# A change to a kernel

A Trainium2 kernel in raw Bass. Each change is traced through the code before it is run; then its result is given, and at the end why.

## The inputs

The reference program's inputs, by name, type and shape:

~~~text
L0_attn_x: float32 [32, 256, 128]
L0_attn_w_qkv: float32 [384, 128]
L0_attn_b_qkv: float32 [384]
L0_attn_w1_write: float32 [64, 128]
L0_attn_w2_write: float32 [64, 128]
L0_attn_w1_read: float32 [64, 128]
L0_attn_w2_read: float32 [64, 128]
L0_attn_w_out: float32 [128, 128]
L0_attn_b_out: float32 [128]
L0_attn_decay_logits: float32 [16]
L0_attn_bias_scale: float32 [16]
L0_ffn_Wg: float32 [128, 8]
L0_ffn_W1: float32 [8, 128, 256]
L0_ffn_W2: float32 [8, 128, 256]
L0_ffn_W3: float32 [8, 256, 128]
L0_c: float32 [32, 128]
L0_wmod: float32 [128, 768]
~~~

## The kernel

This version passes the check below. Parts that the changes do not touch are left out, as marked.

~~~python
import concourse.bass as bass
from concourse import mybir
from contextlib import ExitStack
fp32 = mybir.dt.float32
f32r = mybir.dt.float32r
bf16 = mybir.dt.bfloat16
i32 = mybir.dt.int32
u32 = mybir.dt.uint32
ALU = mybir.AluOpType
ACT = mybir.ActivationFunctionType
AX = mybir.AxisListType
P = 128
NB, T, D = 32, 256, 128
H, DH, PD = 16, 8, 4
NT = T // P
E, HF = 8, 256
# ... lines 17 to 33 left out
        self.sem, self.per = sem, per
def wait(eng, signal, batch, k=None):
    value = batch * signal.per + (signal.per if k is None else k)
    if not isinstance(value, int) or value > 0:
        eng.wait_ge(signal.sem, value)
def settle(eng, settled):
# ... lines 40 to 52 stand in the diff
    return slice(start, start + count) if isinstance(start, int) else bass.ds(start, count)
def one(batch):
    return span(batch, 1)
def live(batch):
    return not isinstance(batch, int) or 0 <= batch < NB
def before(n, b):
    bank, m = JOBS[n][4], n
    while True:
# ... lines 61 to 63 left out
        if JOBS[m][4] == bank and live(b + JOBS[m][3]):
# ... lines 65 to 67 left out
def iterations(engine, body):
    for b in range(-4, 4):
        body(b, b % 2)
    with engine.Fori(2, NB // 2 - 2) as i:
        body(i * 2, 0)
        body(i * 2 + 1, 1)
# ... lines 74 to 80 stand in the diff
        def sb(stack, name, shape, dt=fp32):
            return stack.enter_context(nc.sbuf_tensor(name, shape, dt))
        held = []
        def sem(name):
            held.append(nc.alloc_semaphore(name=name))
# ... lines 86 to 119 left out
        iota8 = a("iota8", [P, E])
# ... lines 121 to 132 left out
def setup(nc, stack, sem, sb, v):
    x, mod, ident = v["x"], v["mod"], v["ident"]
    w_proj, decay = v["w_proj"], v["decay"]
    with stack:
# ... lines 137 to 165 left out
        with nc.Block() as block:
# ... lines 167 to 177 left out
            def _(pool):
# ... lines 179 to 192 left out
                nc.gpsimd.tensor_copy(v["iota8"][:], e_i[:])
# ... lines 194 to 217 left out
                for n in range(2):
                    for kq, half in ((0, 1), (1, 0)):
                        main = v["kq_rows"][n][kq, 0:RAW0].rearrange("(s r) h t -> r h s t", s=NS)[DH:NM]
                        pool.dma_start(main.rearrange("r h s t -> (r h) s t")[:, :, half * P:half * P + P],
                                       zero_rows[0:6 * H].unsqueeze(1).broadcast_to([6 * H, NS, P])).then_inc(v["zeros_stored"], 16)
# ... lines 223 to 256 left out
            def _(act):
                act.dma_start(c_raw[:], v["c"]).then_inc(ld_c, 16)
                act.dma_start(wmod_sb[:], v["wmod"]).then_inc(ld_c, 16)
                act.dma_start(logit[:], v["decay_logits"].rearrange("(a n) -> a n", a=1).broadcast_to([P, H])).then_inc(ld_d, 16)
                act.dma_start(bscale[:], v["bias_scale"].rearrange("(a n) -> a n", a=1).broadcast_to([P, H])).then_inc(ld_v, 16)
                act.dma_start(bias_qkv[:], v["b_qkv"].rearrange("(a n) -> a n", a=1).broadcast_to([P, 3 * D])).then_inc(ld_v, 16)
# ... lines 263 to 280 left out
            def _(dve):
# ... lines 282 to 306 left out
                nc.vector.tensor_copy(log_rep[:], ez[:].unsqueeze(1).broadcast_to([P, 6, H])).then_inc(az_ok, 1)
# ... lines 308 to 328 left out
                nc.vector.tensor_tensor(gates, ga_abs[:], ga_two[:], ALU.mult).then_inc(gates_ok, 1)
                dve.wait_ge(gates_ok, 1)
                step(nc.vector.tensor_scalar(v["gate_bias"][:], mod[:, 2, :], bias_out[:], None, ALU.mult))
def attend(nc, whole, stack, sb, sem, signal, v):
# ... lines 333 to 337 left out
    with stack.enter_context(ExitStack()):
# ... lines 339 to 343 left out
        dim_part = a("dim_part", [P, 3, 2, T], bf16)
        dim_val = a("dim_val", [P, 2, T])
        dim_rest = a("dim_rest", [P, 2, T])
        line_part = a("line_part", [6 * H, 3, 3 * T], bf16)
        line_val = a("line_val", [6 * H, 3 * T])
# ... lines 349 to 352 left out
        square = a("square", [P, KT2, 6, H])
        line_tok = a("line_tok", [P, KT2, 6, H])
        norm_sq = a("norm_sq", [P, KT2, H])
        norm_half = a("norm_half", [P, KT2, H])
# ... lines 357 to 375 left out
        attnT = a("attnT", [P, T])
        yT = a("yT", [P, T])
        h2T = a("h2T", [P, T])
        lg = a("lg", [P, NT, E]); top = a("top", [P, NT, 8]); topi = a("topi", [P, NT, 8], u32)
        topf = a("topf", [P, NT, 8]); gap = a("gap", [P, NT]); egap = a("egap", [P, NT]); eg1 = a("eg1", [P, NT])
        hot = a("hot", [P, NT, 2, E]); hot_sum = a("hot_sum", [P, NT, E], bf16)
# ... lines 382 to 385 left out
        ps = lambda name, shape: stack.enter_context(nc.psum_tensor(name, shape, fp32))
# ... lines 387 to 390 left out
        bank = [ps(f"bank{n}", [P, 512]) for n in range(2)]
        ready = {j: signal("ready_" + j) for _, _, j, _, _ in JOBS}
        used = {j: signal("used_" + j) for _, _, j, _, _ in JOBS}
        sp_settled, dve_settled, pool_settled, init = sem("sp_settled"), sem("dve_settled"), sem("pool_settled"), sem("init")
# ... lines 395 to 397 left out
        outered, crossed, squares, sums, clamped = (signal(n) for n in ("outered", "crossed", "squares", "sums", "clamped"))
        logged, rooted, newton_step, line_turn = signal("logged"), signal("rooted"), signal("newton_step", 5), signal("line_turn")
        dim_high, dim_rested, dim_mid, dim_low = (signal(n) for n in ("dim_high", "dim_rested", "dim_mid", "dim_low"))
        line_decayed, line_high, line_rested, line_mid, line_low = (
            signal(n) for n in ("line_decayed", "line_high", "line_rested", "line_mid", "line_low"))
        dims_stored, lines_stored = signal("dims_stored", 16 * 6), signal("lines_stored", 16 * 12)
# ... lines 404 to 412 left out
        route_step = signal("route_step", 8)
        gapped, gap_exp, probs, hot_added, slots_ready, run_added = (
            signal(n) for n in ("gapped", "gap_exp", "probs", "hot_added", "slots_ready", "run_added"))
# ... lines 416 to 424 left out
        cross_all = flat[:, 0:14 * triple].rearrange("p (k x) -> p k x", k=2)[:, :, 0:6 * triple] \
# ... lines 426 to 428 left out
        with nc.Block() as block:
            @block.sync
            def _(sp):
                def hold(signal, batch, k=None):
                    wait(sp, signal, batch, k)
                    settle(sp, sp_settled)
                def mod_rows(jb, par):
                    hold(staged, jb - 2)
                    sp.dma_start(mod_row[par][:].rearrange("p m d -> p (m d)"),
                                 v["mod_rows"][one(jb), 0:2 * D].broadcast_to([P, 2 * D])).then_inc(mod_loaded[par].sem, 16)
                def slots(par, kq, rows):
                    if rows == "raw":
                        return kq_rows[par][kq, RAW0:TOP].rearrange("(s r) h t -> (r h) s t", s=NS)
                    main = kq_rows[par][kq, 0:RAW0].rearrange("(s r) h t -> r h s t", s=NS)
                    main = main[0:DH] if rows == "dims" else main[DH:NM]
                    return main.rearrange("r h s t -> (r h) s t")
                def spread(dst, parts, kq, done):
                    for s0, count, part in COMP_K if kq == 0 else COMP_Q:
                        src = parts[:, part:part + 1].broadcast_to([parts.shape[0], count, parts.shape[2]]) if kq == 0 else parts[:, 0:count]
                        sp.dma_start(dst[:, s0:s0 + count], src).then_inc(done, 16)
                def store_dims(jb, par):
                    hold(dim_low, jb)
                    for kq in range(2):
                        spread(slots(par, kq, "dims"), dim_part[:, :, kq], kq, dims_stored.sem)
                def store_lines(jb, par):
                    hold(line_low, jb)
                    for kq in range(2):
                        half = slice(kq * P, kq * P + P)
                        spread(slots(par, kq, "raw"), line_part[:, :, kq * T:(kq + 1) * T], kq, lines_stored.sem)
                        spread(slots(par, kq, "decayed")[:, :, half], line_part[:, :, 2 * T + kq * P:2 * T + (kq + 1) * P], kq, lines_stored.sem)
                def load_rows(jb, par, half):
                    heads = slice(8 * half, 8 * half + 8)
                    hold(dims_stored, jb)
                    hold(lines_stored, jb)
                    hold(sc_ready, jb - 2, 4 * half + 4)
                    hold(inc_ready, jb - 2, 4 * half + 4)
                    hold(pre_ready, jb - 1, 4 * half + 1)
                    done = rows_loaded[half].sem
                    sp.dma_start(KT[par][0:TOP, heads, :], kq_rows[par][0, :, heads, :]).then_inc(done, 16)
                    sp.dma_start(QF[par][0:RAW0, heads, :], kq_rows[par][1, 0:RAW0, heads, :]).then_inc(done, 16)
                    sp.dma_start(QI[par][RAW0:TOP, heads, :], kq_rows[par][1, RAW0:TOP, heads, :]).then_inc(done, 16)
                def load_peaks(jb, par, half):
                    hold(used[f"max{half}"], jb)
                    sp.dma_start(QF[par][TOP:TOP + 3, 8 * half:8 * half + 8, :], peakT[half][:]).then_inc(peak_loaded[half].sem, 16)
                def body(b, par):
                    if live(b + 1):
                        load_rows(b + 1, 1 - par, 1)
                    if live(b):
# ... lines 477 to 485 stand in the diff
                        store_dims(b + 3, 1 - par)
                sp.wait_ge(v["mod_stored"], 16)
                sp.wait_ge(v["zeros_stored"], 16 * 4)
                sp.wait_ge(init, 2)
                iterations(sp, body)
            @block.tensor
            def _(pe):
# ... lines 493 to 501 left out
                def scores(b, par, p):
# ... lines 503 to 505 left out
                    for n in range(2):
# ... lines 507 to 509 left out
                        last = nc.tensor.matmul(diagonal(sc, n), causal[:], identb[:].unsqueeze(1).broadcast_to([P, 2, P]),
                                                start=False, stop=True)
                    last.then_inc(sc_ready.sem, 1)
                def prescores(b, par, p):
                    if p % 4 == 0:
                        wait(pe, rows_loaded[p // 4], b)
                    wait(pe, maxed, b, p)
                    for n in range(2):
                        h = 2 * p + n
                        nc.tensor.matmul(pre[:, n, 0:P], QF[par][0:TOP, h, 0:P], KT[par][0:TOP, h, 0:P], start=True, stop=False)
                        nc.tensor.matmul(pre[:, n, P:3 * P], QF[par][0:TOP, h, P:T], KT[par][0:TOP, h, :], start=False, stop=False)
                        last = nc.tensor.matmul(diagonal(pre, n), identb[:], causal[:].unsqueeze(1).broadcast_to([P, 2, P]),
                                                start=False, stop=True)
                    last.then_inc(pre_ready.sem, 1)
                def values_out(b, par, p):
                    if p == 0:
                        wait(pe, used["v"], b)
# ... lines 527 to 537 left out
                def job(n, b, par):
# ... lines 539 to 542 left out
                    if (was := before(n, b)) is not None:
                        wait(pe, used[was[0]], was[1])
                    B = bank[bk]
                    if name == "norm":
                        wait(pe, normed, jb)
                        for t in range(NT):
                            last = nc.tensor.transpose(B[:, t * P:(t + 1) * P], xhat[:, t, :], ident[:])
                    elif name == "kq":
                        wait(pe, used["norm"], jb)
                        for n in range(2):
                            last = nc.tensor.matmul(B[:, n * T:(n + 1) * T], w_proj[:, n * D:(n + 1) * D], hT[par][:, 1:T + 1],
                                                    start=True, stop=True)
                    elif name[:-1] == "line" and name != "lineT":
                        t = int(name[-1])
                        wait(pe, used["norm"], jb)
                        nc.tensor.matmul(B[:, 64:256], hT[par][:, 1 + t * P:1 + (t + 1) * P], w_proj[:, 448:640], start=True, stop=True)
                        last = nc.tensor.matmul(B[:, 0:64], hT[par][:, t * P:(t + 1) * P], w_proj[:, 384:448], start=True, stop=True)
                    elif name == "lineT":
                        wait(pe, line_turn, jb)
                        for k in range(KT2):
                            last = nc.tensor.transpose(B[0:6 * H, k * P:(k + 1) * P], line_tok[:, k].rearrange("p c h -> p (c h)"),
                                                       ident[:])
                    elif name == "v":
                        wait(pe, used["norm"], jb)
                        for t in range(NT):
                            last = nc.tensor.matmul(B[:, t * P:(t + 1) * P], hT[par][:, 1 + t * P:1 + (t + 1) * P],
                                                    w_proj[:, 2 * D:3 * D], start=True, stop=True)
                    elif name[:-1] == "max":
                        half = int(name[-1])
                        wait(pe, peak_split, jb, half + 1)
                        for t in range(NT):
                            last = nc.tensor.matmul(B[0:24, t * P:(t + 1) * P], peak_part[half][:, t].rearrange("p c h -> p (c h)"),
                                                    identb[:], start=True, stop=True)
                    elif name[:-1] == "head":
                        wait(pe, head_out, jb, int(name[-1]) + 1)
                        for t in range(NT):
                            for quad in range(2):
                                last = nc.tensor.transpose(B[:, (2 * t + quad) * P:(2 * t + quad + 1) * P],
                                                           headT[:, quad * T + t * P:quad * T + (t + 1) * P], ident[:])
                    elif name == "attnT":
                        wait(pe, used["head1"], jb)
                        for t in range(NT):
                            last = nc.tensor.transpose(B[:, t * P:(t + 1) * P], attn[:, t, :], ident[:])
                    elif name == "out":
                        wait(pe, used["attnT"], jb)
                        last = nc.tensor.matmul(B[:, 0:T], w_outT[:], attnT[:], start=True, stop=True)
                    elif name == "res":
                        wait(pe, used["out"], jb)
                        for t in range(NT):
                            last = nc.tensor.transpose(B[:, t * P:(t + 1) * P], yT[:, t * P:(t + 1) * P], ident[:])
                    elif name == "norm2":
                        wait(pe, staged, jb)
                        for t in range(NT):
                            last = nc.tensor.transpose(B[:, t * P:(t + 1) * P], stage[par][:, t, 0, 0:D], ident[:])
                    elif name == "rank":
                        wait(pe, hot_added, jb)
                        wait(pe, run_added, jb - 1)
                        nc.tensor.matmul(B[:, 0:NT * E], trib[:], hot_sum[:].rearrange("p t e -> p (t e)"),
                                         start=True, stop=False)
                        nc.tensor.matmul(B[:, E:2 * E], onesb[:], hot_sum[:, 0, :], start=False, stop=False)
                        last = nc.tensor.matmul(B[:, 0:NT * E].rearrange("p (t e) -> p t e", t=NT), onesb[:],
                                                run[:].unsqueeze(1).broadcast_to([P, NT, E]), start=False, stop=True)
                    elif name == "route":
                        wait(pe, used["norm2"], jb)
                        for t in range(NT):
                            last = nc.tensor.matmul(B[:, t * E:(t + 1) * E], h2T[:, t * P:(t + 1) * P], v["wg_sb"][:],
                                                    start=True, stop=True)
                    last.then_inc(ready[name].sem, 1)
                def body(b, par):
                    for p in range(8):
# ... lines 613 to 615 left out
                            scores(b, par, p)
                        if p < 7 and live(b):
                            incidences(b, par, p + 1)
                        if p == 7 and live(b) and live(b + 1):
                            incidences(b + 1, 1 - par, 0)
# ... lines 621 to 627 stand in the diff
                        if p == 0 and live(b - 1):
                            values_out(b - 1, 1 - par, 7)
                        jobs(b, par, p, 2)
                def jobs(b, par, p, place):
                    for n, (slot, where, _, _, _) in enumerate(JOBS):
# ... lines 633 to 637 left out
            def _(dve):
                def body(b, par):
                    for p in range(8):
                        if p == 0 and live(b) and not live(b - 1):
                            weigh(b, 0)
                        if live(b):
# ... lines 644 to 646 left out
                            nc.vector.tensor_tensor(diag, diag, tt[p % 2][:], ALU.add).then_inc(added.sem, 1)
# ... lines 648 to 652 left out
                        pb, pp = prescore(b, p)
                        if live(pb):
                            half, i = pp // 4, 2 * (pp % 4)
                            wait(dve, pre_ready, pb, pp + 1)
                            nc.vector.reduce_max(peak[half][:, i:i + 2, :],
                                                 pre[:, :, 0:3 * P].rearrange("p n (g k) -> p n g k", g=3), AX.X)\
                              .then_inc(maxed.sem, 1)
                            if pp % 4 == 3:
                                split_peaks(pb, half)
                        extras(b, par, p)
                def bank_copies(b, p):
                    if p == 3 and live(b - 3):
                        jb = b - 3
                        wait(dve, ready["rank"], jb)
                        B = bank[BANK["rank"]]
# ... lines 668 to 680 stand in the diff
                    nc.vector.tensor_tensor(
                        tt[p % 2][:], inc[:], decay[:, 2 * p:2 * p + 2, :].unsqueeze(2).broadcast_to([P, 2, NT, P]),
                        ALU.mult).then_inc(weighed.sem, 1)
                def split_peaks(jb, half):
                    wait(dve, maxed, jb, 4 * half + 4)
# ... lines 686 to 688 left out
                    wait(dve, ready[f"max{half}"], jb - 1)
                    part = peak_part[half]
                    nc.vector.tensor_scalar(part[:, :, 0, :], peak_q[:], -1.0, None, ALU.mult).then_inc(peak_step.sem, 1)
                    wait(dve, peak_step, jb, 4 * half + 2)
                    nc.vector.scalar_tensor_tensor(out=peak_rest[:, 0], in0=peak_q[:], scalar=-1.0, in1=part[:, :, 0, :],
                                                   op0=ALU.mult, op1=ALU.subtract).then_inc(peak_step.sem, 1)
# ... lines 695 to 697 left out
                    nc.vector.tensor_tensor(part[:, :, 2, :], peak_rest[:, 0], part[:, :, 1, :], ALU.subtract).then_inc(peak_split.sem, 1)
                def first_stats(jb):
                    wait(dve, normed, jb - 1)
                    settle(dve, dve_settled)
                    for t in range(NT):
                        nc.vector.bn_stats(st1[:, t, :], x_all[:, span(jb * T + t * D, D)]).then_inc(stats.sem, 1)
                    wait(dve, stats, jb, 2)
                    wait(dve, rstd, jb - 1)
                    settle(dve, dve_settled)
                    for t in range(NT):
# ... lines 708 to 746 stand in the diff
                                                slot_at[:].unsqueeze(2).broadcast_to([P, NT, 2, E]), ALU.mult)\
                          .then_inc(route_step.sem, 1)
                        wait(dve, route_step, jb, 5)
                        nc.vector.reduce_sum(slot_f[:].rearrange("p t k -> p (t k)"),
                                             slot_pick[:].rearrange("p t k e -> p (t k) e"), AX.X)\
                          .then_inc(route_step.sem, 1)
                        wait(dve, gap_exp, jb)
                        nc.vector.tensor_scalar(eg1[:], egap[:], 1.0, None, ALU.add).then_inc(route_step.sem, 1)
                        wait(dve, route_step, jb, 6)
                        wait(dve, scattered, jb - 1)
                        nc.vector.tensor_copy(slot_i[:], slot_f[:]).then_inc(slots_ready.sem, 1)
                        wait(dve, route_step, jb, 7)
                        nc.vector.reciprocal(mine[:, :, 0, D + 1], eg1[:]).then_inc(route_step.sem, 1)
                        wait(dve, route_step, jb, 8)
                        nc.vector.tensor_tensor(mine[:, :, 1, D + 1], mine[:, :, 0, D + 1], egap[:], ALU.mult)\
# ... lines 762 to 767 stand in the diff
                        xs = x_all[:, span(jb * T, T)]
                        nc.vector.tensor_tensor(xs, bank[BANK["res"]][:, 0:T], xs, ALU.add).then_inc(used["res"].sem, 1)
                        wait(dve, used["res"], jb)
                        wait(dve, normed2, jb - 1)
                        settle(dve, dve_settled)
                        for t in range(NT):
                            nc.vector.bn_stats(st2[:, t, :], x_all[:, span(jb * T + t * D, D)]).then_inc(stats2.sem, 1)
                        wait(dve, stats2, jb, 2)
                        wait(dve, rstd2, jb - 1)
                        settle(dve, dve_settled)
# ... lines 778 to 792 stand in the diff
                    B = bank[BANK[f"head{half}"]][:, :].rearrange("p (t q r) -> p t q r", t=NT, r=32)
                    nc.vector.reciprocal(rden[:], B[:, :, :, DH]).then_inc(recip.sem, 1)
                    wait(dve, recip, jb, half + 1)
                    if half == 0:
                        wait(dve, ready["attnT"], jb - 1)
                    nc.vector.tensor_tensor(
                        attn[:, :, 64 * half:64 * half + 64].rearrange("p t (q d) -> p t q d", d=DH), B[:, :, :, 0:DH],
                        rden[:].unsqueeze(3).broadcast_to([P, NT, 8, DH]), ALU.mult).then_inc(used[f"head{half}"].sem, 1)
# ... lines 801 to 815 left out
            def _(act):
                def evacuate(name, jb, par):
                    B = bank[BANK[name]]
                    wait(act, ready[name], jb)
                    done = used[name].sem
                    if name == "norm":
                        wait(act, ready["v"], jb - 2)
                        nc.scalar.activation(hT[par][:, 1:T + 1], B[:, 0:T], ACT.Identity, bias=mod[:, 0, one(jb)],
                                             scale=mod[:, 1, one(jb)]).then_inc(done, 1)
                    elif name == "kq":
                        wait(act, dim_rested, jb - 1)
                        for n in range(2):
# ... lines 828 to 836 stand in the diff
                    elif name[:-1] == "line":
                        t = int(name[-1])
                        if t == 0:
                            wait(act, outered, jb - 1)
                        nc.scalar.activation(lines[:, :, t, :], B[:, 0:256].rearrange("p (s i) -> p s i", s=4), ACT.Copy).then_inc(done, 1)
                    elif name == "v":
                        wait(act, pv_ready, jb - 2)
                        nc.scalar.activation(VP[par][:, :, :, 0:DH], B[:, 0:T].rearrange("p (t h d) -> p t h d", t=NT, d=DH),
                                             ACT.Copy).then_inc(done, 1)
                    elif name[:-1] == "max":
                        half = int(name[-1])
                        wait(act, peak_loaded[half], jb - 1)
                        nc.scalar.activation(peakT[half][:], B[0:24, 0:T], ACT.Copy).then_inc(done, 1)
                    elif name == "attnT":
                        nc.scalar.activation(attnT[:], B[:, 0:T], ACT.Copy).then_inc(done, 1)
                    elif name == "out":
                        wait(act, ready["res"], jb - 1)
                        nc.scalar.activation(yT[:], B[:, 0:T], ACT.Identity, bias=v["gate_bias"][:, one(jb)],
                                             scale=mod[:, 2, one(jb)]).then_inc(done, 1)
# ... lines 856 to 861 stand in the diff
                    nc.scalar.activation(PT[p % 2][:], sc[:, :, 0:3 * P], ACT.Exp).then_inc(exped.sem, 1)
                def heads_out(jb, half):
                    wait(act, pv_ready, jb, 4 * half + 4)
                    wait(act, ready[f"head{1 - half}"], jb if half else jb - 1)
                    nc.scalar.activation(headT[:], pv[:, :, :].rearrange("p q t -> p (q t)"),
                                         ACT.Copy).then_inc(head_out.sem, 1)
                def body(b, par):
# ... lines 869 to 896 stand in the diff
                            wait(act, logged, b + 3)
                            wait(act, newton_step, b + 2)
                            nc.scalar.activation(root[:], norm_ln[:], ACT.Exp, scale=-0.5).then_inc(rooted.sem, 1)
                        if p == 2 and live(b - 3):
                            wait(act, gapped, b - 3)
# ... lines 902 to 907 stand in the diff
                def body(b, par):
                    for p in range(8):
                        if p == 0 and live(b + 2):
                            decayed(b + 2)
# ... lines 912 to 915 left out
                        if p == 1 and live(b + 2):
                            wait(pool, line_high, b + 2)
                            nc.gpsimd.tensor_tensor(line_rest[:], line_val[:], line_part[:, 0, :], ALU.subtract).then_inc(line_rested.sem, 1)
                        if p == 2 and live(b + 3):
                            crosses(b + 3)
                        if p == 3 and live(b + 2):
                            wait(pool, line_mid, b + 2)
                            nc.gpsimd.tensor_tensor(line_part[:, 2, :], line_rest[:], line_part[:, 1, :], ALU.subtract).then_inc(line_low.sem, 1)
                        if p == 4 and live(b - 3):
                            count_run(b - 3)
                        if p == 5 and live(b + 3):
                            wait(pool, dim_high, b + 3)
                            nc.gpsimd.tensor_tensor(dim_rest[:], dim_val[:], dim_part[:, 0], ALU.subtract).then_inc(dim_rested.sem, 1)
# ... lines 929 to 932 left out
                        if p == 7 and live(b + 3):
                            wait(pool, dim_mid, b + 3)
                            nc.gpsimd.tensor_tensor(dim_part[:, 2], dim_rest[:], dim_part[:, 1], ALU.subtract).then_inc(dim_low.sem, 1)
                        if p == 7 and live(b + 4):
                            inverse_std(b + 4, var, mv1, ve1, norm_step, rs1, rstd, normed)
                            normalise(b + 4, rstd, mv1, rs1, xhat, norm_step, normed, ready["norm"])
                def inverse_std(jb, var, mv, ve, stepped, rs, done, last_read):
                    wait(pool, var, jb)
                    settle(pool, pool_settled)
                    nc.gpsimd.tensor_scalar(ve[:], mv[:, :, 1], EPS, None, ALU.add).then_inc(stepped.sem, 1)
# ... lines 943 to 945 left out
                def normalise(jb, rstd, mv, rs, xhat, stepped, done, read):
                    each = [P, NT, D]
                    wait(pool, read, jb - 1)
                    nc.gpsimd.tensor_tensor(xhat[:], x_all[:, span(jb * T, T)].rearrange("p (t d) -> p t d", t=NT),
                                            mv[:, :, 0:1].broadcast_to(each), ALU.subtract).then_inc(stepped.sem, 1)
                    wait(pool, rstd, jb)
                    wait(pool, stepped, jb, 2)
                    nc.gpsimd.tensor_tensor(xhat[:], xhat[:], rs[:].unsqueeze(2).broadcast_to(each), ALU.mult)\
                      .then_inc(done.sem, 1)
                def modulate(jb, par):
# ... lines 956 to 958 left out
                    nc.gpsimd.tensor_tensor(xhat2[:], xhat2[:], mod_row[par][:, 1:2, :].broadcast_to(each), ALU.mult)\
                      .then_inc(norm_step2.sem, 1)
                    wait(pool, scattered, jb - 2)
                    wait(pool, ready["norm2"], jb - 2)
                    nc.gpsimd.tensor_copy(stage[par][:, :, :, D].bitcast(i32), v["ids"][:, one(jb)].rearrange("p b t k -> p (b t) k"))
                    wait(pool, norm_step2, jb, 3)
                    nc.gpsimd.tensor_tensor(stage[par][:, :, :, 0:D], xhat2[:].unsqueeze(2).broadcast_to([P, NT, 2, D]),
                                            mod_row[par][:, 0:1, :].unsqueeze(1).broadcast_to([P, NT, 2, D]), ALU.add)\
                      .then_inc(staged.sem, 1)
                def count_run(jb):
                    wait(pool, ready["rank"], jb)
                    nc.gpsimd.tensor_tensor(run[:], run[:], hot_sum[:, 0, :], ALU.add).then_inc(run_half.sem, 1)
                    wait(pool, run_half, jb)
                    nc.gpsimd.tensor_tensor(run[:], run[:], hot_sum[:, 1, :], ALU.add).then_inc(run_added.sem, 1)
                def scatter(jb, par):
# ... lines 974 to 976 left out
                    settle(pool, pool_settled)
# ... lines 978 to 982 left out
                def crosses(jb):
                    wait(pool, used["line1"], jb)
                    wait(pool, crossed, jb - 1)
                    settle(pool, pool_settled)
# ... lines 987 to 997 left out
                    wait(pool, squares, jb - 1)
# ... lines 999 to 1003 left out
                    last.then_inc(crossed.sem, 1)
                def line_values(jb):
                    wait(pool, rooted, jb)
                    a0, a1 = newton
                    nc.gpsimd.tensor_tensor(a0[:], root[:], root[:], ALU.mult).then_inc(newton_step.sem, 1)
                    wait(pool, newton_step, jb, 1)
                    nc.gpsimd.tensor_tensor(a1[:], a0[:], norm_half[:], ALU.mult).then_inc(newton_step.sem, 1)
                    wait(pool, newton_step, jb, 2)
                    nc.gpsimd.tensor_tensor(a0[:], a1[:], three_halves[:].unsqueeze(2).broadcast_to([P, KT2, H]), ALU.add)\
                      .then_inc(newton_step.sem, 1)
                    wait(pool, newton_step, jb, 3)
                    nc.gpsimd.tensor_tensor(a1[:], a0[:], root[:], ALU.mult).then_inc(newton_step.sem, 1)
                    wait(pool, newton_step, jb, 4)
                    nc.gpsimd.tensor_tensor(a0[:], a1[:], v["line_scale"][:], ALU.mult).then_inc(newton_step.sem, 1)
                    wait(pool, newton_step, jb, 5)
                    wait(pool, ready["lineT"], jb - 1)
# ... lines 1020 to 1023 left out
                def decayed(jb):
                    wait(pool, used["lineT"], jb)
                    nc.gpsimd.tensor_tensor(
                        line_val[:, 2 * T:3 * T].rearrange("p (n k) -> p n k", n=2),
                        line_val[:, 0:2 * T].rearrange("p (n k) -> p n k", n=4)[:, 0:4:3, :],
                        v["line_decay"][:], ALU.mult).then_inc(line_decayed.sem, 1)
# ... lines 1030 to 1032 left out
def experts(nc, whole, sb, sem, signal, v):
# ... lines 1034 to 1037 left out
    with whole.enter_context(ExitStack()) as stack:
# ... lines 1039 to 1066 left out
        ps = lambda name, shape: stack.enter_context(nc.psum_tensor(name, shape, fp32))
# ... lines 1068 to 1108 left out
        with nc.Block() as block:
            @block.sync
            def _(sp):
# ... lines 1112 to 1114 left out
                sp.dma_start(gate_row[:].rearrange("p b d -> p (b d)"),
                             v["mod_rows"][:, 2 * D:3 * D].unsqueeze(0).broadcast_to([P, NB, D])).then_inc(gates_loaded, 16)
# ... lines 1117 to 1189 left out
            def _(act):
# ... lines 1191 to 1194 left out
                for e in range(E):
                    act.wait_ge(w_loaded[e // 2], 64)
                    nc.scalar.activation(w_hi[:, e, :], w_raw[:, e].rearrange("p n h -> p (n h)"), ACT.Copy).then_inc(w_high, 1)
                def x_first(i, r):
                    wait(act, x_turned, i, r + 1)
                    nc.scalar.activation(x_hi[r % 2][:], xT[r % 2][:, 0:P], ACT.Copy).then_inc(x_high.sem, 1)
# ... lines 1201 to 1209 left out
                def keep_h(i, r):
                    wait(act, h_turned, i, r + 1)
                    wait(act, y_ready, i, r - 1)
                    nc.scalar.activation(hidT[r % 2][:], hT[r % 2][:, 0:HF], ACT.Copy).then_inc(h_kept.sem, 1)
# ... lines 1214 to 1222 left out
            def _(dve):
# ... lines 1224 to 1233 left out
                nc.vector.tensor_tensor(pad_at[:], y[0][:, 0:E], v["ecol"][:], ALU.add).then_inc(pads_known, 1)
# ... lines 1235 to 1249 left out
                nc.vector.scalar_tensor_tensor(out=row_i[:], in0=tile_base[:], scalar=float(P), in1=row_f[:],
                                               op0=ALU.mult, op1=ALU.add).then_inc(tables_known, 1)
                for e in range(E):
                    dve.wait_ge(w_high, e + 1)
                    nc.vector.tensor_tensor(w_lo[:, e, :], w_raw[:, e].rearrange("p n h -> p (n h)"),
                                            w_hi[:, e, :].bitcast(fp32), ALU.subtract).then_inc(w_low, 1)
                def x_rest(i, r):
                    wait(dve, x_high, i, r + 1)
                    nc.vector.tensor_tensor(x_lo[r % 2][:], xT[r % 2][:, 0:P], x_hi[r % 2][:].bitcast(fp32),
                                            ALU.subtract).then_inc(x_low.sem, 1)
# ... lines 1260 to 1267 left out
                def body(i, count):
                    for r in range(count):
                        wait(dve, silued, i, r + 1)
                        wait(dve, h_turned, i, r - 1)
                        nc.vector.tensor_tensor(hid[r % 2][:], silu[r % 2][:], up[r % 2][:, HF:H2], ALU.mult).then_inc(hidden.sem, 1)
# ... lines 1273 to 1282 left out
                def gate(c):
# ... lines 1284 to 1286 left out
                    nc.vector.tensor_tensor(mine, mine, gate_row[:, 2 * c:2 * c + 2].unsqueeze(2).broadcast_to([P, 2, NT, D]),
                                            ALU.mult).then_inc(gated.sem, 1)
                def add_x(c):
                    q, n = quarter(c)
                    wait(dve, gated, c)
                    nc.vector.tensor_tensor(ya[q][:, n], ya[q][:, n], x_all[:, c * 512:(c + 1) * 512].rearrange("p (n d) -> p n d", d=D),
                                            ALU.add).then_inc(summed.sem, 1)
                for c in range(18):
                    if c < 16:
# ... lines 1296 to 1298 left out
                        nc.vector.tensor_tensor(ya[q][:, n], ya[q][:, n], yb[q][:, n], ALU.add).then_inc(paired.sem, 1)
# ... lines 1300 to 1328 left out
~~~

## The check

Each version is built for the chip and then run in the instruction-level simulator with its race detector on. The run must end, and the outputs must be finite and agree with the reference within bounds. A version can fail by a data race, a semaphore race, a deadlock, NaN or inf, wrong values, a read of memory that it has not written, or a refusal by the build. The simulator fills memory that was never written with NaN and refuses most reads of bytes that still belong to an earlier tile. The race detector takes semaphore waits and drains, with what follows from them, as order. Queue order serves between TensorE's matmuls and transposes, except in the row-tile case below; on another engine it does not order a compute instruction's write after an earlier compute instruction's read, whatever the distance. It also counts as data races, when nothing orders them, two engines on one PSUM bank and 32-partition quadrant, reads included; two matmuls from different row tiles of one tiling mode into one bank and quadrant; and two Pool instructions in which different Q7 cores both read or both write the same 16 partitions, the cores being counted from each operand's start partition. A wait on an engine's compute instruction covers its earlier compute instructions. Most reads of SBUF or PSUM bytes last written under another tensor's name are refused, padding included.

## Change 1, to the kernel above

~~~diff
--- before.py
+++ after.py
@@ -40,13 +40,13 @@
     eng.sem_inc(settled, 1)
 JOBS = [
     (0, 0, "v", 1, 1), (0, 1, "norm", 3, 0),
-    (1, 0, "line0", 3, 0), (1, 1, "head1", -1, 1),
-    (2, 0, "line1", 3, 0), (2, 1, "max1", 0, 1), (2, 2, "rank", -3, 0),
+    (1, 0, "line0", 3, 0), (1, 1, "head1", -1, 1), (1, 2, "line1", 3, 0),
+    (2, 1, "max1", 0, 1), (2, 1, "rank", -3, 0),
     (3, 0, "attnT", -1, 1), (3, 1, "kq", 3, 0), (3, 2, "norm2", -2, 1),
-    (4, 0, "out", -1, 0),
-    (5, 0, "head0", 0, 1),
-    (6, 1, "max0", 1, 0), (6, 2, "res", -1, 1),
-    (7, 0, "route", -2, 0), (7, 1, "lineT", 3, 0),
+    (4, 0, "out", -1, 0), (4, 1, "route", -2, 1),
+    (5, 0, "head0", 0, 1), (5, 1, "max0", 1, 0),
+    (6, 2, "res", -1, 1),
+    (7, 1, "lineT", 3, 0),
 ]
 BANK = {name: bank for _, _, name, _, bank in JOBS}
 def span(start, count):
@@ -74,7 +74,7 @@
     for b in range(NB - 4, NB + 4):
         body(b, b % 2)
 def prescore(b, p):
-    return (b, p + 6) if p < 2 else (b + 1, p - 2)
+    return (b, p + 7) if p < 1 else (b + 1, p - 1)
 def build(nc, x, w_qkv, b_qkv, w1_write, w2_write, w1_read, w2_read, w_out, b_out,
           decay_logits, bias_scale, Wg, W1, W2, W3, c, wmod, out):
     with ExitStack() as whole:
@@ -477,9 +477,10 @@
                         load_peaks(b, par, 1)
                     if live(b + 2):
                         store_lines(b + 2, par)
-                        load_rows(b + 2, par, 0)
                     if live(b + 1):
                         load_peaks(b + 1, 1 - par, 0)
+                    if live(b + 2):
+                        load_rows(b + 2, par, 0)
                     if live(b - 1):
                         mod_rows(b - 1, 1 - par)
                     if live(b + 3):
@@ -621,7 +622,7 @@
                         jobs(b, par, p, 0)
                         pb, pp = prescore(b, p)
                         if live(pb):
-                            prescores(pb, par if p < 2 else 1 - par, pp)
+                            prescores(pb, par if p < 1 else 1 - par, pp)
                         jobs(b, par, p, 1)
                         if p > 0 and live(b):
                             values_out(b, par, p - 1)
@@ -668,13 +669,6 @@
                         nc.vector.tensor_tensor(slot_at[:], B[:, 0:NT * E].rearrange("p (t e) -> p t e", t=NT),
                                                 v["ebase"][:].unsqueeze(1).broadcast_to([P, NT, E]), ALU.add)\
                           .then_inc(used["rank"].sem, 1)
-                    if p == 7 and live(b - 2):
-                        jb = b - 2
-                        wait(dve, ready["route"], jb)
-                        wait(dve, route_step, jb - 1, 2)
-                        B = bank[BANK["route"]]
-                        nc.vector.tensor_copy(lg[:], B[:, 0:NT * E].rearrange("p (t e) -> p t e", t=NT))\
-                          .then_inc(used["route"].sem, 1)
                 def weigh(b, p):
                     wait(dve, inc_ready, b, p + 1)
                     wait(dve, added, b, p - 1)
@@ -708,39 +702,27 @@
                         last = nc.vector.bn_aggr(mv1[:, t, :], st1[:, t, :])
                     last.then_inc(var.sem, 1)
                 def extras(b, par, p):
+                    if p == 4 and live(b - 2):
+                        jb = b - 2
+                        wait(dve, ready["route"], jb)
+                        wait(dve, route_step, jb - 1, 2)
+                        B = bank[BANK["route"]]
+                        nc.vector.tensor_copy(lg[:], B[:, 0:NT * E].rearrange("p (t e) -> p t e", t=NT))\
+                          .then_inc(used["route"].sem, 1)
                     if p == 2 and live(b + 4):
                         first_stats(b + 4)
-                    if p == 0 and live(b - 3):
-                        jb = b - 3
-                        wait(dve, used["route"], jb)
-                        settle(dve, dve_settled)
-                        for t in range(NT):
-                            last = nc.vector.max(top[:, t, :], lg[:, t, :])
-                        last.then_inc(route_step.sem, 1)
-                        wait(dve, route_step, jb, 1)
-                        settle(dve, dve_settled)
-                        for t in range(NT):
-                            last = nc.vector.max_index(topi[:, t, :], top[:, t, :], lg[:, t, :])
-                        last.then_inc(route_step.sem, 1)
-                        wait(dve, gap_exp, jb - 1)
-                        nc.vector.tensor_tensor(gap[:], top[:, :, 1], top[:, :, 0], ALU.subtract).then_inc(gapped.sem, 1)
-                        wait(dve, route_step, jb, 2)
-                        nc.vector.tensor_copy(topf[:], topi[:]).then_inc(route_step.sem, 1)
                     if p == 1 and live(b - 1):
                         heads_norm(b - 1, 1)
-                    if p == 1 and live(b - 3):
-                        jb = b - 3
-                        wait(dve, route_step, jb, 3)
-                        nc.vector.tensor_tensor(
-                            hot[:], v["iota8"][:].unsqueeze(1).unsqueeze(1).broadcast_to([P, NT, 2, E]),
-                            topf[:, :, 0:2].unsqueeze(3).broadcast_to([P, NT, 2, E]), ALU.is_equal)\
-                          .then_inc(route_step.sem, 1)
-                        wait(dve, route_step, jb, 4)
-                        wait(dve, run_added, jb - 1)
-                        wait(dve, ready["rank"], jb - 1)
-                        nc.vector.tensor_tensor(hot_sum[:], hot[:, :, 0, :], hot[:, :, 1, :], ALU.add)\
-                          .then_inc(hot_added.sem, 1)
-                    if p == 4 and live(b - 3):
+                    if p == 3 and live(b + 3):
+                        jb = b + 3
+                        wait(dve, squares, jb)
+                        wait(dve, newton_step, jb - 1)
+                        nc.vector.reduce_sum(norm_sq[:], square[:].rearrange("p k c h -> p k h c"), AX.X).then_inc(sums.sem, 1)
+                        wait(dve, sums, jb)
+                        wait(dve, logged, jb - 1)
+                        nc.vector.tensor_scalar(norm_half[:], norm_sq[:], 1e-24, -0.5, ALU.max, ALU.mult)
+                        nc.vector.tensor_scalar(norm_sq[:], norm_sq[:], 1e-24, None, ALU.max).then_inc(clamped.sem, 1)
+                    if p == 3 and live(b - 3):
                         jb, mine = b - 3, stage[1 - par]
                         wait(dve, used["rank"], jb)
                         nc.vector.tensor_tensor(slot_pick[:], hot[:],
@@ -762,6 +744,34 @@
                           .then_inc(probs.sem, 1)
                     if p == 5 and live(b):
                         heads_norm(b, 0)
+                    if p == 6 and live(b - 2):
+                        jb = b - 2
+                        wait(dve, used["route"], jb)
+                        settle(dve, dve_settled)
+                        for t in range(NT):
+                            last = nc.vector.max(top[:, t, :], lg[:, t, :])
+                        last.then_inc(route_step.sem, 1)
+                        wait(dve, route_step, jb, 1)
+                        settle(dve, dve_settled)
+                        for t in range(NT):
+                            last = nc.vector.max_index(topi[:, t, :], top[:, t, :], lg[:, t, :])
+                        last.then_inc(route_step.sem, 1)
+                        wait(dve, gap_exp, jb - 1)
+                        nc.vector.tensor_tensor(gap[:], top[:, :, 1], top[:, :, 0], ALU.subtract).then_inc(gapped.sem, 1)
+                        wait(dve, route_step, jb, 2)
+                        nc.vector.tensor_copy(topf[:], topi[:]).then_inc(route_step.sem, 1)
+                    if p == 6 and live(b - 2):
+                        jb = b - 2
+                        wait(dve, route_step, jb, 3)
+                        nc.vector.tensor_tensor(
+                            hot[:], v["iota8"][:].unsqueeze(1).unsqueeze(1).broadcast_to([P, NT, 2, E]),
+                            topf[:, :, 0:2].unsqueeze(3).broadcast_to([P, NT, 2, E]), ALU.is_equal)\
+                          .then_inc(route_step.sem, 1)
+                        wait(dve, route_step, jb, 4)
+                        wait(dve, run_added, jb - 1)
+                        wait(dve, ready["rank"], jb - 1)
+                        nc.vector.tensor_tensor(hot_sum[:], hot[:, :, 0, :], hot[:, :, 1, :], ALU.add)\
+                          .then_inc(hot_added.sem, 1)
                     if p == 7 and live(b - 1):
                         jb = b - 1
                         wait(dve, ready["res"], jb)
@@ -778,15 +788,6 @@
                         for t in range(NT):
                             last = nc.vector.bn_aggr(mv2[:, t, :], st2[:, t, :])
                         last.then_inc(var2.sem, 1)
-                    if p == 4 and live(b + 3):
-                        jb = b + 3
-                        wait(dve, squares, jb)
-                        wait(dve, newton_step, jb - 1)
-                        nc.vector.reduce_sum(norm_sq[:], square[:].rearrange("p k c h -> p k h c"), AX.X).then_inc(sums.sem, 1)
-                        wait(dve, sums, jb)
-                        wait(dve, logged, jb - 1)
-                        nc.vector.tensor_scalar(norm_half[:], norm_sq[:], 1e-24, -0.5, ALU.max, ALU.mult)
-                        nc.vector.tensor_scalar(norm_sq[:], norm_sq[:], 1e-24, None, ALU.max).then_inc(clamped.sem, 1)
                 def heads_norm(jb, half):
                     wait(dve, ready[f"head{half}"], jb)
                     wait(dve, used[f"head{1 - half}"], jb if half else jb - 1)
@@ -828,9 +829,6 @@
                             last = nc.scalar.activation(dim_val[:, n, :], B[:, n * T:(n + 1) * T], ACT.Identity,
                                                         bias=bias_kq[:, n:n + 1])
                         last.then_inc(done, 1)
-                        wait(act, used["kq"], jb)
-                        wait(act, dims_stored, jb - 1)
-                        nc.scalar.activation(dim_part[:, 0], dim_val[:], ACT.Copy).then_inc(dim_high.sem, 1)
                     elif name == "lineT":
                         wait(act, line_low, jb - 1)
                         nc.scalar.activation(line_val[:, 0:2 * T], B[0:6 * H, :], ACT.Copy).then_inc(done, 1)
@@ -856,6 +854,10 @@
                     elif name == "norm2":
                         wait(act, ready["route"], jb - 1)
                         nc.scalar.activation(h2T[:], B[:, 0:T], ACT.Copy).then_inc(done, 1)
+                def squared(jb):
+                    wait(act, crossed, jb)
+                    wait(act, sums, jb - 1)
+                    nc.scalar.activation(square[:].rearrange("p (k t) r h -> p k t (r h)", k=2), cross_all, ACT.Square).then_inc(squares.sem, 1)
                 def exponentials(b, p):
                     wait(act, added, b, p + 1)
                     wait(act, pv_ready, b, p - 1)
@@ -869,28 +871,33 @@
                     for p in range(8):
                         if live(b):
                             exponentials(b, p)
+                        if p == 0 and live(b + 2):
+                            wait(act, line_decayed, b + 2)
+                            wait(act, lines_stored, b + 1)
+                            nc.scalar.activation(line_part[:, 0, :], line_val[:], ACT.Copy).then_inc(line_high.sem, 1)
                         small = [(name, off) for slot, _, name, off, bk in JOBS if slot == p and live(b + off)]
                         for name, off in small:
-                            if name[:-1] != "head" and name not in ("res", "route", "rank"):
+                            if name[:-1] != "head" and name not in ("res", "route", "rank", "v"):
                                 evacuate(name, b + off, (par + off) % 2)
+                            if name == "attnT" and live(b + 3):
+                                squared(b + 3)
+                        if p == 3 and live(b + 3) and not live(b - 1):
+                            squared(b + 3)
                         if p == 0 and live(b - 1):
                             heads_out(b - 1, 1)
+                        if p == 0 and live(b + 1):
+                            evacuate("v", b + 1, 1 - par)
                         if p == 4 and live(b):
                             heads_out(b, 0)
                         if p == 6 and live(b + 3):
                             wait(act, dim_rested, b + 3)
                             nc.scalar.activation(dim_part[:, 1], dim_rest[:], ACT.Copy).then_inc(dim_mid.sem, 1)
-                        if p == 0 and live(b + 2):
-                            wait(act, line_decayed, b + 2)
-                            wait(act, lines_stored, b + 1)
-                            nc.scalar.activation(line_part[:, 0, :], line_val[:], ACT.Copy).then_inc(line_high.sem, 1)
                         if p == 2 and live(b + 2):
                             wait(act, line_rested, b + 2)
                             nc.scalar.activation(line_part[:, 1, :], line_rest[:], ACT.Copy).then_inc(line_mid.sem, 1)
                         if p == 4 and live(b + 3):
-                            wait(act, crossed, b + 3)
-                            wait(act, sums, b + 2)
-                            nc.scalar.activation(square[:].rearrange("p (k t) r h -> p k t (r h)", k=2), cross_all, ACT.Square).then_inc(squares.sem, 1)
+                            wait(act, dims_stored, b + 2)
+                            nc.scalar.activation(dim_part[:, 0], dim_val[:], ACT.Copy).then_inc(dim_high.sem, 1)
                         if p == 5 and live(b + 3):
                             wait(act, clamped, b + 3)
                             nc.scalar.activation(norm_ln[:], norm_sq[:], ACT.Ln).then_inc(logged.sem, 1)
@@ -902,6 +909,7 @@
                             wait(act, probs, b - 4)
                             nc.scalar.activation(egap[:], gap[:], ACT.Exp).then_inc(gap_exp.sem, 1)
                 act.wait_ge(init, 2)
+                nc.scalar.preload_act_table_set("natural_log_exp_and_others")
                 iterations(act, body)
             @block.gpsimd
             def _(pool):
~~~

### Trace

1. The hunks, in order.
 - JOBS: line1 moves to (1,2), max1 and rank to (2,1), route to (4,1) on bank 1 (from bank 0), max0 to (5,1). Res and lineT keep their places.
 - `prescore`: job 7 of b at p=0, then b+1 at p-1. PE parity becomes `p < 1`.
 - SP: `load_rows(b + 2, par, 0)` moves behind `load_peaks(b + 1, ..., 0)`.
 - DVE: the route copy moves from p=7 to p=4. Top/hot moves from p=0/1 for b-3 to p=6 for b-2. Slot picking and norm_sq move to p=3.
 - ACT: the `dim_part[:, 0]` copy leaves `evacuate("kq")` for p=4 and loses `wait(act, used["kq"], jb)`. `squared` is new, line_high moves to the front of p=0, v is evacuated after heads_out, and a table preload is added.

2. Banks in list order. Bank 0: norm, line0, line1, rank, kq, out, max0, lineT. Bank 1: v, head1, max1, attnT, norm2, route, head0, res. Does each job still wait for its predecessor? `wait(pe, used[was[0]], was[1])` is driven by the list. Parts of `before` are left out, so its walk is taken from the printed lines. Within a slot the places agree with list order, so waits and issue order match. Example: route for b-2 at slot 4 follows norm2 (ACT, p=3), and head0 at slot 5 waits for the DVE copy at p=4. No cycle appears.

3. Prescores. At b=-1, p=1 gives (0,0), and at b=0, p=0 gives (0,7). At b=31, p=0 gives (31,7), and later p gives batch 32, which is not live. Rows for (0,0) come from SP at b=-2, and rows for (0,4) from `load_rows(0, ..., 1)` at b=-1, needed at p=5. The latter holds pre_ready(-1,5), a nonpositive value, so it is skipped. In a middle trip b=10, `load_rows(11, ..., 1)` holds pre_ready(10,5), met in trip 9 at p=5. That closes.

4. SP order. Could `load_peaks(b+1, ..., 0)` in front of load_rows stall? It needs max0 of b+1 at slot 5, which needs split_peaks after pp=3, at p=4. Those rows were loaded in the preceding trip. The moved load feeds prescores(b+2,0), in the next trip at p=1. It does not stall.

5. Route counts, `route_step` being 8 per batch. Trip b=10: p=3 takes batch 7 through steps 5 to 8, then p=6 takes batch 8 through 1 to 4. Trip 11, p=3 takes batch 8 from 5 to 8. The increments stay in ascending batch order. Is `hot` overwritten at p=6 while slot_pick of p=3 still reads it? `wait(dve, route_step, jb, 5)` follows that read, so the read is finished. `gap` has `wait(dve, gap_exp, jb - 1)`: gap_exp(7) is ACT at p=2 of trip 10. hot_sum waits run_added(7), which is Pool at p=4, behind rank at p=2. All of these are satisfied.

6. `squared`. In steady trips it runs after attnT in ACT p=3 and waits `crossed` of b+3 (Pool p=2, behind line1 on ACT p=1). DVE waits `squares` at the end of p=3, after the additions that ACT's exponentials need. For b=-3 to 0 attnT is not live, and `if p == 3 and live(b + 3) and not live(b - 1)` calls it instead. The two cases are exclusive and cover all batches.

7. line_high and v. line_decayed(b+2) comes from Pool at p=0, behind used lineT of the preceding trip, and lines_stored(b+1) from SP in the preceding trip. v moved behind heads_out, which waits pv_ready for values_out(b-1,7); PE reaches that at p=0 without needing v's evacuation. The next bank-1 job, head1 at slot 1, waits for `used["v"]`. No loop here.

8. The dim_val copy. Writer, ACT p=3: `nc.scalar.activation(dim_val[:, n, :], ...)`, with `last.then_inc(done, 1)`. Reader, ACT p=4: `nc.scalar.activation(dim_part[:, 0], dim_val[:], ACT.Copy)`, behind `wait(act, dims_stored, b + 2)` alone. The deleted `wait(act, used["kq"], jb)` was the direct order. Does anything else order the read after the write?
 - Middle trip b=10: kq of 13 is evacuated at p=3. `out` of 9 is the next bank-0 job, so PE waits used kq(13) before it. ACT evacuates `out` at p=4 ahead of the copy, behind `wait(act, ready["out"], jb)`. The chain is kq write, used kq, PE out, ready out, ACT. It is ordered.
 - First trip with kq live, b=-3, jb=0: `out` is batch -4 and not live. Exponentials and heads_out of batch -3 are not live either, nor is route of -5.

9. All ACT waits at b=-3 after the kq write, then. At p=3, norm2 is not live, and `squared(0)` waits crossed(0) and sums(-1), the latter skipped. crossed(0) depends on Pool's wait for used line1(0), an ACT instruction of p=1, earlier than kq. At p=4 the copy has `dims_stored` of batch -1: value -96+96 = 0, so `wait` emits nothing. PE's first wait on used kq(0) is for lineT at slot 7. No semaphore chain from kq's increment gets back to ACT before the read.

10. Could ACT queue order serve? One Square lies between write and read. The stated check takes semaphore waits and drains as order, and gives queue order only to TensorE. The Trainium skill's page on VectorE reports a ScalarE accumulator output read stale as the next op's scale, and the compiler treating same-engine read-after-write as needing a semaphore; it says one intervening DVE op removed its measured case. That is a timing observation, not an order. The code itself waits in the like place: `wait(act, logged, b + 3)` guards ACT's read of its own norm_ln. The same gap appears at b=-2 and -1.

11. Other users of these bytes. Pool's dim_rest waits dim_high, issued after the copy, and the next kq evacuation waits dim_rested, so overwrites are safe. dims_stored(b+2) protects dim_part from the store. `preload_act_table_set` touches no printed buffer; the Trainium skill confirms that a set with both exp and ln exists.

12. Weighing: slots, counts and banks hold, and no deadlock is seen. The one open place is the unguarded ACT read of dim_val in the prologue, on every schedule, met first at b=-3, p=4. The forecast is a data race there. What remains uncertain is whether the detector accepts ACT's own queue for a read behind a write one instruction away.

Verdict before the run: it fails with a data race (chance of passing: 27 in 100).

### Result

The version failed with a data race.

~~~text
RaceCondition: Single-core race (core 0)
READ(dim_val) without proper synchronization with prior op WRITE(dim_val) which is Activation instruction #18, but this READ is only synchronized with Activation instructions through #17.
Prior Instruction I-5562 : ACT Activation wait:S[ready_kq]>=1 out=[dt.float32@dim_val_set:[[512, 128], [1, 256]]] in=[dt.float32@bank0_set:[[512, 128], [1, 256]], dt.float32@bias_kq_set:[[2, 128], [1, 1]], 1, 0] func=ActivationFunctionType.Identity 
Current Instruction I-5566 : ACT Activation out=[dt.bfloat16@dim_part_set:[[1536, 128], [1, 512]]] in=[dt.float32@dim_val_set:[[512, 128], [1, 512]], 0, 1, 0] func=ActivationFunctionType.Copy  update:S[dim_high]++1
~~~

## Trying a fix

Step 9, with steps 8 and 10, found it: write I-5562 of `dim_val` is Activation instruction #18, read I-5566 is synchronized only through #17. The moved copy lost `wait(act, used["kq"], jb)`. A repair can restore that count for batch b + 3 beside the copy, where it holds on every trip.

~~~diff
--- before.py
+++ after.py
@@ -897,4 +897,5 @@
                             nc.scalar.activation(line_part[:, 1, :], line_rest[:], ACT.Copy).then_inc(line_mid.sem, 1)
                         if p == 4 and live(b + 3):
+                            wait(act, used["kq"], b + 3)
                             wait(act, dims_stored, b + 2)
                             nc.scalar.activation(dim_part[:, 0], dim_val[:], ACT.Copy).then_inc(dim_high.sem, 1)
~~~

The kq evacuation of b + 3 runs on ACT at p=3 and increments `used["kq"]` once per batch, so the restored wait is met by an earlier instruction and cannot form a loop. It orders the copy at b=-3, -2 and -1 as well as in steady trips. No memory or increment is added. The remaining risk is a second race that stopping at this one hid, among the moved route, peak and square steps; their printed waits hold. Chance of passing: 84 in 100.

The patched version passed the check.

The run confirms that the restored wait closes the race and that the check finds no second fault behind it; the patched version was not run on a chip. The patch cures the fault: the wait counts the increment on the last kq activation, so it covers both halves. It gives up no moved job, and where `out` already carries the order it only repeats it. No other place to mend shows, though no hunk was tested alone.

## Why change 1 failed

The deciding rule is the stated check: between compute instructions, waits and drains, with what follows from them, make order, and queue order serves only between TensorE's matmuls and transposes, except in the row-tile case. ScalarE's own queue therefore did not order this read after its write. Before the change, `wait(act, used["kq"], jb)` stood between them inside `evacuate("kq")`.

Harm on a chip is unclear: the stale same-engine reads in step 10 were not measured on ScalarE with a Square between.

The trace in hindsight. The forecast was right, for the reported cause. Steps 8 and 9 decided it: the lost wait, then that no semaphore chain from kq's increment gets back to ACT before the read at b=-3.

Step 1 is false at "max1 and rank to (2,1)": max1 stood at (2,1) already; only rank moved, from (2,2). Nothing depended on it.

Step 10's "The same gap appears at b=-2 and -1" holds by the printed lines, but only b=-3 is in the message. At b=0 `out` of batch -1 is still not live, but there ACT's exponentials wait for `added` ahead of the copy, and DVE raises that count behind its wait for `squares`, so the read is ordered. Step 8's middle-trip chain and step 9's lineT wait rest on `before`, partly left out.

The result settles step 12's doubt: the detector does not accept ACT's queue for this read. The wait in the patched version stands on every trip with a live kq, so it closes the gap in those later trips as well.

To carry over. When a read is moved away from its producer on the same queue of any engine but TensorE and its wait is dropped, look for a semaphore chain in every trip, the first live trips above all, where waits of non-positive value vanish and neighbouring jobs are not live.
